# A change to a kernel

A Trainium2 kernel in raw Bass. Each change is traced through the code before it is run; then its result is given, and at the end why.

## The inputs

The reference program's inputs, by name, type and shape:

~~~text
x: float32 [2, 2048, 512]
ctx_1024: float32 [2, 128, 512]
mask_1xSxS2_ff0: float32 [1, 2048, 128]
L0_xattn_kernel_q: float32 [1, 1, 512, 512]
L0_xattn_kernel_k: float32 [1, 1, 512, 512]
L0_xattn_kernel_v: float32 [1, 1, 512, 512]
L0_xattn_bias_q: float32 [512]
L0_xattn_bias_k: float32 [512]
L0_xattn_bias_v: float32 [512]
L0_ffn_weight: float32 [512, 512]
L0_ffn_bias: float32 [512]
L1_xattn_W: float32 [512, 1024]
L1_xattn_b: float32 [512]
L1_ffn_Wg: float32 [512, 16]
L1_ffn_bg: float32 [16]
L1_ffn_w1: float32 [16, 512, 512]
L1_ffn_b1: float32 [16, 1]
L1_ffn_w2: float32 [16, 512, 512]
L1_ffn_b2: float32 [16, 1]
L1_ffn_w3: float32 [16, 512, 512]
L1_ffn_b3: float32 [16, 1]
~~~

## The kernel

This version passes the check below. Parts that the changes do not touch are left out, as marked.

~~~python
from collections import namedtuple
from contextlib import ExitStack
import numpy as np
import concourse.bass as bass
from concourse import mybir
F32 = mybir.dt.float32
F32R = mybir.dt.float32r
FP8 = mybir.dt.float8e4
U32 = mybir.dt.uint32
ALU = mybir.AluOpType
ACT = mybir.ActivationFunctionType
AX_X = mybir.AxisListType.X
P = 128
QBLK = 32
FP6_MAX = 7.5
FP6_TO_FP8 = 64.0
SCALE_FLOOR = 1e-30
LN_EPS = 1e-5
LOWEST = -3.0e38
def build(nc, io):
    B, S, D = io.x.shape
    KEYS = io.mask_t.shape[0]
    E = io.wg.shape[1]
    TOP = P
    C = D // P
    GRP = 4
    GT = GRP * P
    N = B * S // P
    G = N // GRP
    GB = G // B
    NB = D // QBLK
    SEG = G * E
    ROWS = B * E
    CB = B * KEYS
    assert D == 512 and KEYS == P and SEG == P and C == GRP and S % GT == 0
    ctx = ExitStack()
    sem_names = """
        c_ident c_misc c_ctx c_vbias c_late c_wq c_wk c_wv c_wf c_wc1 c_wc2
        a_set d_set g_set p_set d_chain g_chain
        p_av p_t1 p_t2 p_t3 p_t4 p_q p_f p_c p_s p_l
        d_x1 d_st1 d_st2 d_st3 d_st4 d_lo1 d_lo2 d_lo3 d_lo4 d_x2 d_x3 d_xs d_q8 d_amax d_s d_shi
        a_xn1 a_xc a_xn3 a_xn4 a_hi1 a_hi2 a_hi3 a_hi4 a_q a_s a_l
        g_r1 g_r2 g_r3 g_r4 g_x1b g_xd g_qlo g_x2b g_slo
        k_top k_cand k_sum k_exp k_tr k_out k_pos a_soft
        a_w d_w g_w p_tok a_thi d_tlo a_h d_hhi g_hlo p_h p_y d_y
    """.split()
    sm = namedtuple("Semaphores", sem_names)(*[ctx.enter_context(nc.semaphore(n)) for n in sem_names])
    XR = 10
    RAW = 3
    WR = 5
    sem_x = [ctx.enter_context(nc.semaphore(f"x_in{i}")) for i in range(XR)]
    sem_mask = [ctx.enter_context(nc.semaphore(f"mask_in{i}")) for i in range(2)]
    sem_seg = [ctx.enter_context(nc.semaphore(f"logits_out{i}")) for i in range(2)]
    sem_bn = [ctx.enter_context(nc.semaphore(f"sums{i}")) for i in range(4)]
    sem_x3 = [ctx.enter_context(nc.semaphore(f"x3_out{i}")) for i in range(2)]
    sem_xn4 = [ctx.enter_context(nc.semaphore(f"xn4_out{i}")) for i in range(2)]
    sem_raw = [ctx.enter_context(nc.semaphore(f"raw_in{i}")) for i in range(RAW)]
    sem_tok = [[ctx.enter_context(nc.semaphore(f"tok_in{i}{b}")) for b in range(B)] for i in range(2)]
    sem_add = [ctx.enter_context(nc.semaphore(f"added{b}")) for b in range(B)]
    top = [-(-nc.sbuf_base // 64) * 64]
    def place(name, shape, dt=F32, at=None):
        size = int(np.prod(shape[1:])) * mybir.dt.size(dt)
        off = top[0] if at is None else at
        if at is None:
            top[0] = off + -(-size // 32) * 32
        return nc.alloc_sbuf_tensor_at(name, shape, dt, offset=off)
    ident = place("ident", [P, P])
    segbase = place("segbase", [P, 1])
    bq = place("bq", [P, C])
    bk = place("bk", [P, C])
    bg = place("bg", [E, 1])
    eps_exp = place("minus_half", [P, 1])
    fbias = place("ffn_bias", [P, D])
    cbias = place("mix_bias", [P, B, D])
    at_seg = top[0]
    seg = place("seg_logits", [P, GT])
    b1 = place("b1", [P, E])
    b2 = place("b2", [P, E])
    b3 = place("b3", [P, E])
    slots = [12, 4, 4, 4]
# ... lines 81 to 127 left out
    KB = 1024
# ... lines 129 to 157 left out
    es = place("es", [ROWS, GB])
    w_raw = [place(f"w_raw{i}", [P, C, D]) for i in range(RAW)]
    w_h = [place(f"w_h{i}", [P, C, D], F32R) for i in range(WR)]
    w_l = [place(f"w_l{i}", [P, C, D], F32R) for i in range(WR)]
    tok = [place(f"tok{i}", [P, B, D]) for i in range(2)]
    tok_h, tok_l = place("tokT_h", [P, C, B * P], F32R), place("tokT_l", [P, C, B * P], F32R)
    h32 = [place(f"h32_{i}", [P, 2 * B * P]) for i in range(2)]
    h_h = [place(f"hT_h{i}", [P, C, B * P], F32R) for i in range(2)]
    h_l = [place(f"hT_l{i}", [P, C, B * P], F32R) for i in range(2)]
    y = [[place(f"y{i}{b}", [P, D]) for b in range(B)] for i in range(2)]
    assert top[0] <= nc.sbuf_usable_end, (top[0], nc.sbuf_usable_end)
    def banks(*names):
        return [ctx.enter_context(nc.psum_tensor(n, [P, GT], F32)) for n in names]
    ps = banks(*[f"bank{i}" for i in range(8)])
    ps_ta, ps_tb, ps_q, ps_av, ps_f, ps_c, ps_s = ps[0], ps[1], ps[2:4], ps[4], ps[5], ps[6], ps[7]
    ps_wf = (ps_ta, ps_av, ps_f, ps_c)
    ps_tok, ps_hid, ps_y = ps[0:2], ps[2:6], ps[6:8]
    def chunked(w):
        return w.rearrange("(c p) n -> p c n", p=P)
    def rows_on_all(v, n):
        return v.rearrange("(a n) -> a n", a=1).to_broadcast([P, n])
    def link(eng, ins, sem, chain):
        chain[0] += 1
        ins.then_inc(sem, 1)
        eng.wait_ge(sem, chain[0])
    def three_passes(pe, out, pairs):
        last = None
        n = 0
        for a_h, a_l, b_h, b_l in pairs:
            for a, b in ((a_h, b_h), (a_h, b_l), (a_l, b_h)):
                last = pe.matmul(out, a, b, start=(n == 0), stop=(n == 3 * len(pairs) - 1))
                n += 1
        return last
    def four_transposes(pe, bank, src):
        for c in range(C):
            last = pe.transpose(bank[:, c * P:(c + 1) * P], src[:, c * P:(c + 1) * P], ident[:, :])
        return last
    def blocks(t):
        return t.rearrange("p (n k) -> p n k", k=QBLK)
    def spread(s, n):
        return s.unsqueeze(2).to_broadcast([P, n, QBLK])
    def in4(bank):
        return bank[:, :].rearrange("p (c t) -> p c t", c=C)
    def batch(k):
        return k // (N // B)
    def cols(j):
        return slice((j % GRP) * P, (j % GRP + 1) * P)
    LAST = N + 3
    def valid(j):
        return 0 <= j < N
    def q_of(n):
        return n // GRP, n % GRP, n
    def q_units(k):
        n = k + GRP + 1
        return q_of(n) if n < N else None
    def scores_of(k):
        g = (k + 1) // GRP
        return g if (k + 1) % GRP == 0 and 0 <= g < G else None
    def logits_of(k):
        g = (k - 6) // GRP
        return g if (k - 6) % GRP == 0 and 0 <= g < G else None
    def counts(order):
        at = {what: n + 1 for n, what in enumerate(order.split())}
        at["all"] = len(order.split())
        return at
    A = counts("wq ctx wk wv k k wc2 cm wf wf wf wf wc1")
    V = counts("wq ctx wk wg mean k k wf8 v v wf wf wf wf cm wc2 bias bias")
    T = counts("k k v v wf wf wf wf mix mix")
    GS = counts("half wv wf wc1")
    order = [(0, 0), (0, 1)]
    for e in range(1, E):
        order += [(e, 0), (e - 1, 2), (e, 1)]
    order += [(E - 1, 2)]
    when = {w: i for i, w in enumerate(order)}
    on_pool = [i < 4 or i % 3 == 2 for i in range(len(order))]
    lo_count = [sum(1 for n in range(i + 1) if on_pool[n] == on_pool[i]) for i in range(len(order))]
    AHEAD = 3
    def lo_done(eng, i):
        eng.wait_ge(sm.g_w if on_pool[i] else sm.d_w, lo_count[i])
    def phase1_over(eng):
        eng.wait_ge(sm.p_c, N)
        eng.wait_ge(sm.p_l, G)
        eng.wait_ge(sm.d_x3, N)
        eng.wait_ge(sm.a_l, G)
        for s in range(2):
            eng.wait_ge(sem_x3[s], 16 * (N // 2))
            eng.wait_ge(sem_xn4[s], 16 * (N // 2))
            eng.wait_ge(sem_seg[s], 16 * (G // 2))
    def setup_over(eng):
        eng.wait_ge(sm.a_set, A["all"])
        eng.wait_ge(sm.d_set, V["all"])
        eng.wait_ge(sm.p_set, T["all"])
    def w1_split(eng):
        eng.wait_ge(sm.g_set, GS["all"])
    def used(eng, i):
        e, layer = order[i]
        if layer == 2:
            eng.wait_ge(sm.p_y, B * (e + 1))
        else:
            eng.wait_ge(sm.p_h, 4 * e + 2 * layer + 2)
    block = ctx.enter_context(nc.Block())
    @block.sync
    def _(sp):
        def load_x(j):
            if j >= XR:
                sp.wait_ge(sm.d_x1, j - XR + 1)
            sp.dma_start(x_in[j % XR][:, :], x_tiles[j]).then_inc(sem_x[j % XR], 16)
        def load_mask(g):
            if g >= 2:
                sp.wait_ge(sm.d_s, g - 1)
            s = (g % GB) * GT
            sp.dma_start(mask[g % 2][:, :], io.mask_t[:, s:s + GT]).then_inc(sem_mask[g % 2], 16)
# ... lines 270 to 300 left out
        sp.dma_start(bg[:, :], io.bg).then_inc(sm.c_late, 16)
        sp.dma_start(segbase[:, :], io.segbase).then_inc(sm.c_late, 16)
        sp.dma_start(fbias[:, :], rows_on_all(io.bf, D)).then_inc(sm.c_late, 16)
        for b in range(B):
            sp.dma_start(cbias[:, b, :], rows_on_all(io.bc, D)).then_inc(sm.c_late, 16)
        for dst, src in ((b1, io.b1), (b2, io.b2), (b3, io.b3)):
            sp.dma_start(dst[:, :], rows_on_all(src, E)).then_inc(sm.c_late, 16)
        for k in range(0, LAST + 1):
            if k + XR < N:
                load_x(k + XR)
            g = k // GRP
            if k % GRP == 0 and 1 < g + 1 < G:
                load_mask(g + 1)
            j = k - 3
            if valid(j):
                sp.wait_ge(sm.d_x3, j + 1)
                sp.dma_start(out_tiles[j], x3[j % 2][:, :]).then_inc(sem_x3[j % 2], 16)
                sp.wait_ge(sm.a_xn4, j + 1)
                sp.dma_start(xn4_tiles[j], xn4[j % 2][:, :]).then_inc(sem_xn4[j % 2], 16)
            g = logits_of(k - 1)
            if g is not None:
                sp.wait_ge(sm.a_l, g + 1)
                first = g // GB * E * GB + g % GB
                sp.dma_start(seg[first:first + (E - 1) * GB + 1:GB, :], lt[:, :]).then_inc(sem_seg[g % 2], 16)
        def load_raw(i):
            e, layer = order[i]
            if i >= RAW:
                sp.wait_ge(sm.a_w, i - RAW + 1)
                lo_done(sp, i - RAW)
            sp.dma_start(w_raw[i % RAW][:, :, :], chunked(io.w[layer][e])).then_inc(sem_raw[i % RAW], 16)
        phase1_over(sp)
        for i in range(RAW):
            load_raw(i)
        sp.wait_ge(sm.k_top, 1)
        sp.wait_ge(sm.a_soft, 1)
        sp.dma_start(cand[:, :, :], pack[:, :]).then_inc(sm.k_cand, 16)
        for i in range(RAW, len(order)):
            load_raw(i)
    @block.tensor
    def _(pe):
        def keep_warm(n, w, bank):
            for _ in range(n):
                pe.matmul(bank[:, :], w[:, 0, 0:P], w[:, 0, :], start=True, stop=True)
        def t1(j):
            pe.wait_ge(sm.a_xn1, j + 1)
            if j == 0:
                pe.wait_ge(sm.c_ident, 16)
            if j >= 10:
                pe.wait_ge(sm.d_lo2, j - 9)
            elif j >= 1:
                pe.wait_ge(sm.d_lo1, j)
            four_transposes(pe, ps_tb, xn1).then_inc(sm.p_t1, 1)
        def t4(j):
            pe.wait_ge(sm.a_xn4, j + 1)
            pe.wait_ge(sm.d_lo3, min(j + 2, N))
            if j >= 1:
                pe.wait_ge(sm.d_lo4, j)
            four_transposes(pe, ps_ta, xn4[j % 2]).then_inc(sm.p_t4, 1)
        def t2(j):
            pe.wait_ge(sm.g_xd, j + 1)
            pe.wait_ge(sm.d_lo1, min(j + 10, N))
            if j >= 1:
                pe.wait_ge(sm.d_lo2, j)
            four_transposes(pe, ps_tb, xd).then_inc(sm.p_t2, 1)
        def t3(j):
            pe.wait_ge(sm.a_xn3, j + 1)
            if j >= 2:
                pe.wait_ge(sm.d_lo4, j - 1)
            elif j >= 1:
                pe.wait_ge(sm.d_lo3, j)
            four_transposes(pe, ps_ta, xn3).then_inc(sm.p_t3, 1)
        def q_chunk(g, c, n):
            if n == 0:
                pe.wait_ge(sm.a_set, A["wq"])
                pe.wait_ge(sm.d_set, V["wq"])
            pe.wait_ge(sm.d_lo1, GRP * (g + 1))
            if n >= 2:
                pe.wait_ge(sm.a_q, n - 1)
            xh, xl = xT1[g % 2]
            e = slice(c * P, (c + 1) * P)
            three_passes(pe, ps_q[n % 2][:, :], [(wq_h[:, d, e], wq_l[:, d, e], xh[:, d, :], xl[:, d, :])
                                                 for d in range(C)]).then_inc(sm.p_q, 1)
        def scores(g):
            b = g // GB
            pe.wait_ge(sm.g_qlo, GRP * (g + 1))
            if g == 0:
                pe.wait_ge(sm.d_set, V["v"])
            pe.wait_ge(sm.a_s, g)
            pe.wait_ge(sm.a_l, max(0, g - 1))
            keys = slice(b * KEYS, (b + 1) * KEYS)
            three_passes(pe, ps_s[:, :], [(k_h[:, c, keys], k_l[:, c, keys], q_h[:, c, :], q_l[:, c, :])
                                          for c in range(C)]).then_inc(sm.p_s, 1)
        def attend(j):
            g, b = j // GRP, batch(j)
            pe.wait_ge(sm.g_slo, g + 1)
            pe.wait_ge(sm.d_x1, j)
            three_passes(pe, ps_av[:, :], [(s_h[:, cols(j)], s_l[:, cols(j)], v_h[:, b, :], v_l[:, b, :])])\
                .then_inc(sm.p_av, 1)
        def ffn(j):
            pe.wait_ge(sm.d_lo2, j + 1)
            pe.wait_ge(sm.d_x2, j)
            three_passes(pe, ps_f[:, :], [(xd_h[:, d, :], xd_l[:, d, :], wf_h[:, d, :], wf_l[:, d, :])
                                          for d in range(C)]).then_inc(sm.p_f, 1)
        def mix(j):
            pe.wait_ge(sm.d_lo3, j + 1)
            pe.wait_ge(sm.d_x3, j)
            three_passes(pe, ps_c[:, :], [(x3_h[:, d, :], x3_l[:, d, :], wc_h[:, d, :], wc_l[:, d, :])
                                          for d in range(C)]).then_inc(sm.p_c, 1)
        def logits(g):
            pe.wait_ge(sm.d_lo4, GRP * (g + 1))
            pe.wait_ge(sm.a_s, min(g + 2, G))
            pe.wait_ge(sm.a_l, g)
            three_passes(pe, ps_s[0:E, :], [(wg_h[:, d, :], wg_l[:, d, :], x4_h[:, d, :], x4_l[:, d, :])
                                            for d in range(C)]).then_inc(sm.p_l, 1)
        def keys():
            pe.wait_ge(sm.a_set, A["wk"])
            pe.wait_ge(sm.d_set, V["wk"])
            for c in range(C):
                e = slice(c * P, (c + 1) * P)
                out = (ps_av, ps_f)[c // 2][:, (c % 2) * CB:(c % 2 + 1) * CB]
                last = three_passes(pe, out, [(tw_h[:, d, e], tw_l[:, d, e], ctx_h[:, d, :], ctx_l[:, d, :])
                                              for d in range(C)])
                if c % 2:
                    last.then_inc(sm.p_set, 1)
        def values():
            pe.wait_ge(sm.a_set, A["wv"])
            pe.wait_ge(sm.g_set, GS["wv"])
            for b in range(B):
                keys = slice(b * KEYS, (b + 1) * KEYS)
                three_passes(pe, (ps_c, ps_s)[b][:, :],
                             [(ctx_h[:, d, keys], ctx_l[:, d, keys], wv_h[:, d, :], wv_l[:, d, :])
                              for d in range(C)]).then_inc(sm.p_set, 1)
        def ffn_weights():
            pe.wait_ge(sm.g_set, GS["wf"])
            pe.wait_ge(sm.d_set, V["v"])
            for kc in range(C):
                for oc in range(C):
                    last = pe.transpose(ps_wf[kc][:, oc * P:(oc + 1) * P],
                                        stage[3][:, oc, kc * P:(kc + 1) * P], ident[:, :])
                last.then_inc(sm.p_set, 1)
        def mean_mix():
            pe.wait_ge(sm.a_set, A["wc2"])
            pe.wait_ge(sm.d_set, V["wc2"])
            for b in range(B):
                three_passes(pe, (ps_av, ps_f)[b][:, :],
                             [(cm_h[:, d * B + b, :], cm_l[:, d * B + b, :], tw_h[:, d, :], tw_l[:, d, :])
                              for d in range(C)]).then_inc(sm.p_set, 1)
# ... lines 448 to 468 left out
        for k in range(LAST + 1):
# ... lines 470 to 481 left out
            if valid(k - 3):
                if not q_units(k):
                    pe.wait_ge(sm.a_q, N)
                    keep_warm(4 if valid(k) else 9, wq_h, ps_q[0])
                t4(k - 3)
            if valid(k):
                t2(k)
            if valid(k + 1):
                attend(k + 1)
            if valid(k - 2):
                mix(k - 2)
            if logits_of(k) is not None:
                if not valid(k):
                    keep_warm(6, wq_h, ps_q[0])
                logits(logits_of(k))
        phase1_over(pe)
        pe.wait_ge(sm.k_sum, 1)
        pe.transpose(ps[1][:, 0:ROWS], top_i[:, :], ident[0:ROWS, 0:ROWS]).then_inc(sm.k_tr, 1)
        pe.wait_ge(sm.k_out, 1)
        pe.transpose(ps[0][:, 0:ROWS], top_v[:, :], ident[0:ROWS, 0:ROWS]).then_inc(sm.k_tr, 1)
        def tokens(e):
            for b in range(B):
                pe.wait_ge(sem_tok[e % 2][b], 16 * (e // 2 + 1))
                if e == 0:
                    pe.wait_ge(sm.k_pos, 2)
                else:
                    pe.wait_ge(sm.d_tlo, B * (e - 1) + b + 1)
                four_transposes(pe, ps_tok[b], tok[e % 2][:, b, :]).then_inc(sm.p_tok, 1)
        def weights(i):
            pe.wait_ge(sm.a_w, i + 1)
            lo_done(pe, i)
            return w_h[i % WR], w_l[i % WR]
        def hidden(e, layer):
            i = when[(e, layer)]
            wh, wl = weights(i)
            if layer == 0:
                pe.wait_ge(sm.d_tlo, B * (e + 1))
                xh, xl = tok_h, tok_l
            else:
                pe.wait_ge(sm.g_hlo, 4 * e + 2)
                xh, xl = h_h[0], h_l[0]
            for pair in range(2):
                n = 4 * e + 2 * layer + pair
                if n >= 4:
                    pe.wait_ge(sm.a_h, n - 3)
                for o in range(2):
                    c = 2 * pair + o
                    f = slice(c * P, (c + 1) * P)
                    last = three_passes(pe, ps_hid[n % 4][:, o * B * P:(o + 1) * B * P],
                                        [(wh[:, d, f], wl[:, d, f], xh[:, d, :], xl[:, d, :]) for d in range(C)])
                last.then_inc(sm.p_h, 1)
        def outputs(e):
            i = when[(e, 2)]
            wh, wl = weights(i)
            pe.wait_ge(sm.g_hlo, 4 * e + 4)
            for b in range(B):
                n = B * e + b
                if e >= 1:
                    pe.wait_ge(sm.d_y, n - 1)
                t = slice(b * P, (b + 1) * P)
                three_passes(pe, ps_y[b][:, :], [(h_h[1][:, d, t], h_l[1][:, d, t], wh[:, d, :], wl[:, d, :])
                                                 for d in range(C)]).then_inc(sm.p_y, 1)
        wh, _ = weights(0)
        pe.wait_ge(sm.k_pos, 2)
        keep_warm(7, wh, ps_y[0])
        tokens(0)
        keep_warm(8, wh, ps_y[0])
        for e in range(E):
            hidden(e, 0)
            if e == 0:
                keep_warm(8, wh, ps_y[0])
            if e + 1 < E:
                tokens(e + 1)
            if e >= 1:
                outputs(e - 1)
            hidden(e, 1)
        pe.wait_ge(sm.a_h, 4 * E - 3)
        keep_warm(12, wh, ps_hid[0])
        outputs(E - 1)
    @block.scalar
    def _(act):
        def norm(which, j, src, dst, sem, g_sem):
            act.wait_ge(g_sem, j + 1)
            r = rstd[which]
            n = j % slots[which]
            act.activation(dst[:, :], src[:, :], ACT.Identity, bias=r[:, n, 2:3], scale=r[:, n, 1:2])\
                .then_inc(sem, 1)
        def hi(sem, dst, src):
            act.activation(dst, src, ACT.Copy).then_inc(sem, 1)
        def setup(what):
            if what == "wq":
# ... lines 573 to 580 left out
            if what == "k":
                act.wait_ge(sm.c_misc, CONSTS)
                kt = s32[:, :].rearrange("p (a t) -> p a t", a=2)
                for c in range(C):
# ... lines 585 to 587 left out
                    ins = act.activation(kt[:, c % 2, :], (ps_av, ps_f)[c // 2][:, (c % 2) * CB:(c % 2 + 1) * CB],
                                         ACT.Relu, bias=bk[:, c:c + 1])
                    if c % 2:
                        ins.then_inc(sm.a_set, 1)
# ... lines 592 to 610 left out
        def norm1(j):
            act.wait_ge(sm.p_t1, j)
            norm(0, j, x_in[j % XR], xn1, sm.a_xn1, sm.g_r1)
        def hi1(j):
            act.wait_ge(sm.p_t1, j + 1)
            act.wait_ge(sm.p_q, max(0, GRP * (j // GRP - 1)))
            hi(sm.a_hi1, xT1[j // GRP % 2][0][:, :, cols(j)], in4(ps_tb))
        def q_relu(g, c, n):
            if n == 0:
                act.wait_ge(sm.c_misc, CONSTS)
            act.wait_ge(sm.p_q, n + 1)
            if n >= 2:
                act.wait_ge(sm.g_qlo, n - 1)
            act.activation(q32[n % 2][:, :], ps_q[n % 2][:, :], ACT.Relu, bias=bq[:, c:c + 1])
            act.wait_ge(sm.p_s, g)
            act.activation(q_h[:, c, :], ps_q[n % 2][:, :], ACT.Relu, bias=bq[:, c:c + 1]).then_inc(sm.a_q, 1)
        def s_relu(g):
            act.wait_ge(sm.p_s, g + 1)
            act.wait_ge(sm.g_slo, g)
            if g == 0:
                act.wait_ge(sm.d_set, V["v"])
            act.activation(s32[:, :], ps_s[:, :], ACT.Relu, scale=float(D) ** -0.5).then_inc(sm.a_s, 1)
        norm1(0)
        hi1(0)
# ... lines 635 to 667 left out
        for k in range(LAST + 1):
# ... lines 669 to 671 left out
            if valid(j):
                act.wait_ge(sm.d_st2, j + 1)
                act.wait_ge(sm.d_q8, j)
                act.activation(xc[:, :], x1[j % 2][:, :], ACT.Identity, bias=mv[1][:, j % 4, 0:1], scale=-1.0)\
                    .then_inc(sm.a_xc, 1)
            j = k - 2
# ... lines 678 to 682 left out
            if g is not None:
# ... lines 684 to 686 left out
                if g >= 1:
                    act.wait_ge(sem_seg[(g - 1) % 2], 16 * ((g - 1) // 2 + 1))
                act.activation(lt[:, :], ps_s[0:E, :], ACT.Identity, bias=bg[:, 0:1]).then_inc(sm.a_l, 1)
            j = k + 9
            if valid(j):
# ... lines 692 to 716 left out
                norm(2, j, x2[j % 2], xn3, sm.a_xn3, sm.g_r3)
            j = k + 10
            if valid(j):
                norm1(j)
        phase1_over(act)
        def split_hi(i):
            act.wait_ge(sem_raw[i % RAW], 16 * (i // RAW + 1))
            if i >= WR:
                used(act, i - WR)
            hi(sm.a_w, w_h[i % WR][:, :, :], w_raw[i % RAW][:, :, :])
        act.wait_ge(sm.k_exp, 1)
        act.activation(exps[:, :], seg[:, :], ACT.Exp, bias=negm[:, 0:1], accum_out=pack[:, 2 * TOP:2 * TOP + 1])\
            .then_inc(sm.a_soft, 1)
        for i in range(AHEAD):
            split_hi(i)
        act.wait_ge(sm.k_exp, 2)
        act.activation(eg[:, :], cand[:, :, 0], ACT.Exp, bias=gmax[:, 1:2]).then_inc(sm.a_soft, 1)
        act.wait_ge(sm.k_exp, 3)
        act.activation(ge[1][:, 0:TOP], top_v[:, :], ACT.Exp, bias=gmax[:, 1:2]).then_inc(sm.a_soft, 1)
        def token_hi(e):
            for b in range(B):
                act.wait_ge(sm.p_tok, B * e + b + 1)
                act.wait_ge(sm.p_h, max(0, 4 * (e - 1) + 2))
                hi(sm.a_thi, tok_h[:, :, b * P:(b + 1) * P], in4(ps_tok[b]))
        def relu(e, layer, pair):
            n = 4 * e + 2 * layer + pair
            act.wait_ge(sm.p_h, n + 1)
            if n >= 2:
                act.wait_ge(sm.g_hlo, n - 1)
            act.activation(h32[n % 2][:, :], ps_hid[n % 4][:, :], ACT.Relu, bias=(b1, b2)[layer][:, e:e + 1])\
                .then_inc(sm.a_h, 1)
        token_hi(0)
        nxt = AHEAD
        for e in range(E):
            if nxt < len(order):
                split_hi(nxt)
                nxt += 1
            relu(e, 0, 0)
            relu(e, 0, 1)
            if e + 1 < E:
                token_hi(e + 1)
            for _ in range(2):
                if nxt < len(order) and e > 0:
                    split_hi(nxt)
                    nxt += 1
            relu(e, 1, 0)
            relu(e, 1, 1)
        assert nxt == len(order)
    @block.vector
    def _(dve):
        chain = [0]
        def then(ins):
            link(dve, ins, sm.d_chain, chain)
        bn_count = [0] * 4
        def sums(which, j, src):
            dve.bn_stats(bn6[which][:, j % 2, :], src[:, :]).then_inc(sem_bn[which], 1)
            bn_count[which] += 1
        def mean_var(which, j, sem):
            dve.wait_ge(sem_bn[which], bn_count[which])
            dve.bn_aggr(mv[which][:, j % slots[which], :], bn6[which][:, j % 2, :]).then_inc(sem, 1)
        def stats(which, j, src, sem):
            sums(which, j, src)
            mean_var(which, j, sem)
        def lo(sem, dst, src, hi_part):
            dve.tensor_tensor(dst, src, hi_part, ALU.subtract).then_inc(sem, 1)
        def quantise_scales(am, r75, sc, rec):
            then(dve.tensor_scalar(sc, am, r75, SCALE_FLOOR, ALU.mult, ALU.max))
            then(dve.reciprocal(rec, sc))
        def setup(what):
            if what == "wg":
                dve.wait_ge(sm.c_misc, CONSTS)
                then(dve.tensor_copy(wg_h[:, :, :], wg_raw[:, :, :]))
                lo(sm.d_set, wg_l[:, :, :], wg_raw[:, :, :], wg_h[:, :, :])
            if what == "wq":
                dve.wait_ge(sm.a_set, A["wq"])
                lo(sm.d_set, wq_l[:, :, :], stage[0][:, :, :], wq_h[:, :, :])
            if what == "ctx":
                dve.wait_ge(sm.a_set, A["ctx"])
                lo(sm.d_set, ctx_l[:, :, :], ctx_raw[:, :, :], ctx_h[:, :, :])
            if what == "wk":
                dve.wait_ge(sm.a_set, A["wk"])
                lo(sm.d_set, tw_l[:, :, :], stage[1][:, :, :], tw_h[:, :, :])
            if what == "k":
                kt = s32[:, :].rearrange("p (a t) -> p a t", a=2)
                for h in range(2):
                    dve.wait_ge(sm.a_set, A["k"] - 1 + h)
                    then(dve.tensor_copy(k_h[:, 2 * h:2 * h + 2, :], kt))
                    lo(sm.d_set, k_l[:, 2 * h:2 * h + 2, :], kt, k_h[:, 2 * h:2 * h + 2, :])
            if what == "v":
                dve.wait_ge(sm.c_vbias, 16)
                for b in range(B):
# ... lines 808 to 811 left out
                    then(dve.tensor_copy(v_h[:, b, :], s32[:, :]))
                    lo(sm.d_set, v_l[:, b, :], s32[:, :], v_h[:, b, :])
            if what == "wf8":
                dve.wait_ge(sm.c_wf, 16)
# ... lines 816 to 824 left out
            if what == "wf":
                for kc in range(C):
                    dve.wait_ge(sm.a_set, A["wf"] - C + 1 + kc)
                    lo(sm.d_set, wf_l[:, kc, :], ps_wf[kc][:, :], wf_h[:, kc, :])
            if what == "mean":
                then(dve.tensor_reduce(cmean[:, :], ctx_raw[:, :, :].rearrange("p c (b t) -> p (c b) t", b=B),
                                       AX_X, ALU.add))
                dve.tensor_scalar(cmean[:, :], cmean[:, :], 1.0 / KEYS, None, ALU.mult).then_inc(sm.d_set, 1)
            if what == "cm":
                dve.wait_ge(sm.a_set, A["cm"])
                lo(sm.d_set, cm_l[:, :, :], cmean[:, :].unsqueeze(2).to_broadcast([P, C * B, P]), cm_h[:, :, :])
            if what == "wc2":
                dve.wait_ge(sm.a_set, A["wc2"])
                lo(sm.d_set, tw_l[:, :, :], stage[1][:, :, :], tw_h[:, :, :])
            if what == "bias":
                dve.wait_ge(sm.c_late, LATE)
                for b in range(B):
# ... lines 842 to 844 left out
        def stats1(j):
            dve.wait_ge(sem_x[j % XR], 16 * (j // XR + 1))
            stats(0, j, x_in[j % XR], sm.d_st1)
        def lo1(j):
            i = j // GRP % 2
            dve.wait_ge(sm.a_hi1, j + 1)
            lo(sm.d_lo1, xT1[i][1][:, :, cols(j)], in4(ps_tb), xT1[i][0][:, :, cols(j)])
        def s_mask(g):
            dve.wait_ge(sm.a_s, g + 1)
            dve.wait_ge(sem_mask[g % 2], 16 * (g // 2 + 1))
            dve.tensor_tensor(s32[:, :], s32[:, :], mask[g % 2][:, :], ALU.add).then_inc(sm.d_s, 1)
            dve.wait_ge(sm.d_s, g + 1)
            dve.wait_ge(sm.p_av, GRP * g)
            dve.tensor_copy(s_h[:, :], s32[:, :]).then_inc(sm.d_shi, 1)
# ... lines 859 to 888 left out
        stats1(9)
        setup("bias")
        setup_over(dve)
        for k in range(LAST + 1):
# ... lines 893 to 935 left out
            if valid(j):
                dve.wait_ge(sm.a_hi3, j + 1)
                lo(sm.d_lo3, x3_l[:, :, :], in4(ps_ta), x3_h[:, :, :])
            j = k + 9
            if valid(j):
# ... lines 941 to 955 left out
            if valid(k - 3):
                j = k - 3
                dve.wait_ge(sm.a_hi4, j + 1)
                lo(sm.d_lo4, x4_l[:, :, cols(j)], in4(ps_ta), x4_h[:, :, cols(j)])
            j = k + 10
            if valid(j):
                mean_var(0, j, sm.d_st1)
            if valid(k):
                dve.wait_ge(sm.a_hi2, k + 1)
                lo(sm.d_lo2, xd_l[:, :, :], in4(ps_tb), xd_h[:, :, :])
        phase1_over(dve)
        last = seg
        for r in range(TOP // 8):
            now = seg if r == 0 else left[r % 3]
            eight = pack[:, 8 * r:8 * r + 8]
            chain[0] += 1
# ... lines 972 to 977 left out
            if r + 1 < TOP // 8:
                then(dve.match_replace(left[(r + 1) % 3][:, :], eight, now[:, :], LOWEST))
            else:
                then(dve.max_index(pos[:, 8 * r:8 * r + 8], eight, now[:, :]))
            last = now
# ... lines 983 to 986 left out
        def put(ins):
            chain[0] += 1
            ins.then_inc(sm.d_chain, 1)
            return chain[0]
        def need(n):
            dve.wait_ge(sm.d_chain, n)
# ... lines 993 to 1000 left out
        while reach:
            def half(t, h, s=reach):
                return t[:, :].rearrange("p (n h s) -> p n h s", h=2, s=s)[:, :, h, :]
            def part(t, s=reach):
                return t[:, 0:TOP].rearrange("p (n s) -> p n s", s=s)
            a, b, c, d = lv[now], li[now], lv[1 - now], li[1 - now]
            stages.append(Stage(half(a, 0), half(a, 1), half(b, 0), half(b, 1),
                                half(c, 0), half(d, 0), half(c, 1), half(d, 1), part))
            now = 1 - now
            reach //= 2
# ... lines 1011 to 1013 left out
        values_done = ids_done = chain[0]
        for i in range(len(stages) + 1):
            v = stages[i] if i < len(stages) else None
            w = stages[i - 1] if i >= 1 else None
            if v:
                need(values_done)
# ... lines 1020 to 1026 left out
                values_done = put(dve.tensor_tensor(v.high_v, v.va, v.vb, ALU.max))
            if w:
                need(minus)
                times = put(dve.tensor_tensor(step, was_a, step, ALU.mult))
            if v and v.low_v is not None:
                values_done = put(dve.tensor_tensor(v.low_v, v.va, v.vb, ALU.min))
            if w:
                need(times)
                if w.low_i is not None:
                    put(dve.tensor_tensor(w.low_i, w.ia, step, ALU.subtract))
                ids_done = put(dve.tensor_tensor(w.high_i, w.ib, step, ALU.add))
            if i == len(stages) - 1:
                need(values_done)
                dve.tensor_copy(gmax[:, 2:3], gmax[:, 1:2]).then_inc(sm.k_exp, 1)
        need(ids_done)
        dve.wait_ge(sm.a_soft, 2)
        dve.tensor_tensor(es[:, :], eg[:, :], cand[:, :, 2 * TOP], ALU.mult).then_inc(sm.k_sum, 1)
        dve.wait_ge(sm.k_sum, 1)
        then(dve.tensor_reduce(gmax[:, 2:3], es[:, :], AX_X, ALU.add))
        then(dve.reciprocal(gmax[:, 3:4], gmax[:, 2:3]))
        dve.wait_ge(sm.k_tr, 1)
        dve.tensor_copy(ids[:, :], ps[1][:, 0:ROWS]).then_inc(sm.k_pos, 1)
        dve.wait_ge(sm.a_soft, 3)
        dve.tensor_scalar(top_v[:, :], ge[1][:, 0:TOP], gmax[:, 3:4], None, ALU.mult).then_inc(sm.k_out, 1)
        dve.wait_ge(sm.k_tr, 2)
        dve.tensor_copy(vals[:, :], ps[0][:, 0:ROWS]).then_inc(sm.k_pos, 1)
        dve.wait_ge(sm.k_pos, 2)
        def split_lo(i):
            if on_pool[i]:
                return
            dve.wait_ge(sm.a_w, i + 1)
            lo(sm.d_w, w_l[i % WR][:, :, :], w_raw[i % RAW][:, :, :], w_h[i % WR][:, :, :])
        def token_lo(e):
            for b in range(B):
                t = slice(b * P, (b + 1) * P)
                dve.wait_ge(sm.a_thi, B * e + b + 1)
                lo(sm.d_tlo, tok_l[:, :, t], in4(ps_tok[b]), tok_h[:, :, t])
        def hidden_hi(e, layer, pair):
            n = 4 * e + 2 * layer + pair
            dve.wait_ge(sm.a_h, n + 1)
            if layer == 0:
                dve.wait_ge(sm.p_h, 4 * e)
            else:
                dve.wait_ge(sm.p_y, B * e)
            src = h32[n % 2][:, :].rearrange("p (a t) -> p a t", a=2)
            dve.tensor_copy(h_h[layer][:, 2 * pair:2 * pair + 2, :], src).then_inc(sm.d_hhi, 1)
        def weighted(e, b):
            dve.wait_ge(sm.p_y, B * e + b + 1)
            if e >= 2:
                dve.wait_ge(sem_add[b], 16 * (e - 1))
            dve.tensor_scalar(y[e % 2][b][:, :], ps_y[b][:, :], b3[:, e:e + 1], vals[:, b * E + e:b * E + e + 1],
                              ALU.add, ALU.mult).then_inc(sm.d_y, 1)
        token_lo(0)
        nxt = AHEAD
        for i in range(nxt):
            split_lo(i)
        for e in range(E):
            if nxt < len(order):
                split_lo(nxt)
                nxt += 1
            hidden_hi(e, 0, 0)
            hidden_hi(e, 0, 1)
            if e + 1 < E:
                token_lo(e + 1)
            for n in range(2):
                if nxt < len(order) and e > 0:
                    split_lo(nxt)
                    nxt += 1
                if e >= 1:
                    weighted(e - 1, n)
            hidden_hi(e, 1, 0)
            hidden_hi(e, 1, 1)
        for b in range(B):
            weighted(E - 1, b)
    @block.gpsimd
    def _(pool):
        chain = [0]
        def then(ins):
            link(pool, ins, sm.g_chain, chain)
        def rstd_of(which, j, d_sem, sem):
            r, m = rstd[which][:, j % slots[which], :], mv[which][:, j % slots[which], :]
            pool.wait_ge(d_sem, j + 1)
            then(pool.tensor_scalar(r[:, 0:1], m[:, 1:2], LN_EPS, None, ALU.add))
            then(pool.tensor_tensor(r[:, 1:2], r[:, 0:1], eps_exp[:, :], ALU.pow))
            if which == 1:
                pool.tensor_scalar(r[:, 2:3], r[:, 1:2], 1.0 / FP6_MAX, None, ALU.mult).then_inc(sem, 1)
            else:
                pool.tensor_scalar(r[:, 2:3], m[:, 0:1], r[:, 1:2], -1.0, ALU.mult, ALU.mult).then_inc(sem, 1)
        def lo(sem, dst, src, hi_part):
            pool.tensor_tensor(dst, src, hi_part, ALU.subtract).then_inc(sem, 1)
        pool.memset(eps_exp[:, :], -0.5).then_inc(sm.g_set, 1)
        pool.wait_ge(sm.g_set, GS["half"])
        def q_lo(g, c, n):
            pool.wait_ge(sm.a_q, n + 1)
            lo(sm.g_qlo, q_l[:, c, :], q32[n % 2][:, :], q_h[:, c, :])
        def s_lo(g):
            pool.wait_ge(sm.d_shi, g + 1)
            lo(sm.g_slo, s_l[:, :], s32[:, :], s_h[:, :])
        def rstd1(j):
            rstd_of(0, j, sm.d_st1, sm.g_r1)
# ... lines 1127 to 1134 left out
        pool.wait_ge(sm.a_set, A["wv"])
        lo(sm.g_set, wv_l[:, :, :], stage[2][:, :, :], wv_h[:, :, :])
        q_lo(*q_of(1))
        rstd1(7)
# ... lines 1139 to 1148 left out
        pool.wait_ge(sm.p_set, T["wf"])
        lo(sm.g_set, wc_l[:, :, :], stage[0][:, :, :], wc_h[:, :, :])
        q_lo(*q_of(4))
        setup_over(pool)
        for k in range(LAST + 1):
            if valid(k):
                rstd_of(1, k, sm.d_st2, sm.g_r2)
            if valid(k - 2):
                j = k - 2
                pool.wait_ge(sm.a_xn3, j + 1)
                pool.tensor_tensor(x2[j % 2][:, :], x2[j % 2][:, :], cbias[:, batch(j), :], ALU.add)\
                    .then_inc(sm.g_x2b, 1)
            if valid(k - 3):
                rstd_of(3, k - 3, sm.d_st4, sm.g_r4)
            if valid(k):
                pool.wait_ge(sm.d_xs, k + 1)
                then(pool.tensor_scalar(xs64[:, :], xs[:, :], FP6_TO_FP8, None, ALU.mult))
                pool.wait_ge(sm.d_q8, k + 1)
                pool.wait_ge(sm.p_t2, k)
                pool.tensor_tensor(blocks(xd[:, :]), blocks(q8[:, :]), spread(xs64[:, :], NB), ALU.mult)\
                    .then_inc(sm.g_xd, 1)
            if valid(k):
                pool.wait_ge(sm.a_xc, k + 1)
                pool.tensor_tensor(x1[k % 2][:, :], x1[k % 2][:, :], fbias[:, :], ALU.add).then_inc(sm.g_x1b, 1)
            if valid(k - 1):
                rstd_of(2, k - 1, sm.d_st3, sm.g_r3)
            g = scores_of(k)
            if g is not None:
                s_lo(g)
            if q_units(k):
                q_lo(*q_units(k))
            if valid(k + 10):
                rstd_of(0, k + 10, sm.d_st1, sm.g_r1)
        phase1_over(pool)
        def split_lo(i):
            if on_pool[i]:
                pool.wait_ge(sm.a_w, i + 1)
                lo(sm.g_w, w_l[i % WR][:, :, :], w_raw[i % RAW][:, :, :], w_h[i % WR][:, :, :])
        def gather(e):
            if e >= 2:
                pool.wait_ge(sm.p_tok, B * (e - 1))
            for b in range(B):
                r = b * E + e
                pool.indirect_dma_start(
                    out=tok[e % 2][:, b, :], out_offset=None, in_=io.xn4,
                    in_offset=bass.IndirectOffsetOnAxis(ap=ids[:, r:r + 1], axis=0),
                ).then_inc(sem_tok[e % 2][b], 16)
        def hidden_lo(e, layer, pair):
            n = 4 * e + 2 * layer + pair
            pool.wait_ge(sm.d_hhi, n + 1)
            src = h32[n % 2][:, :].rearrange("p (a t) -> p a t", a=2)
            part = slice(2 * pair, 2 * pair + 2)
            lo(sm.g_hlo, h_l[layer][:, part, :], src, h_h[layer][:, part, :])
        def add(e):
            for b in range(B):
                r = b * E + e
                pool.wait_ge(sm.d_y, B * e + b + 1)
                if e >= 1:
                    pool.wait_ge(sem_add[b], 16 * e)
                pool.indirect_dma_start(
                    out=out_rows, out_offset=bass.IndirectOffsetOnAxis(ap=ids[:, r:r + 1], axis=0),
                    in_=y[e % 2][b][:, :], in_offset=None, compute_op=ALU.add,
                ).then_inc(sem_add[b], 16)
        out_rows = io.out.rearrange("b s d -> (b s) d")
        for i in range(AHEAD):
            split_lo(i)
        pool.wait_ge(sm.k_pos, 1)
        gather(0)
        gather(1)
        nxt = AHEAD
        for e in range(E):
            if nxt < len(order):
                split_lo(nxt)
                nxt += 1
            hidden_lo(e, 0, 0)
            hidden_lo(e, 0, 1)
            if e + 2 < E:
                gather(e + 2)
            for n in range(2):
                if nxt < len(order) and e > 0:
                    split_lo(nxt)
                    nxt += 1
            if e >= 1:
                add(e - 1)
            hidden_lo(e, 1, 0)
            hidden_lo(e, 1, 1)
        add(E - 1)
        for b in range(B):
            pool.wait_ge(sem_add[b], 16 * E)
    ctx.close()
INPUTS = [
    ("x", "x", None),
    ("ctx_t", "ctx_1024", lambda a: a.reshape(-1, a.shape[-1]).T),
    ("mask_t", "mask_1xSxS2_ff0", lambda a: a[0].T),
    ("wq", "L0_xattn_kernel_q", lambda a: a[0, 0]),
    ("wk", "L0_xattn_kernel_k", lambda a: a[0, 0]),
    ("wv", "L0_xattn_kernel_v", lambda a: a[0, 0]),
    ("bq", "L0_xattn_bias_q", lambda a: a.reshape(-1, P).T),
    ("bk", "L0_xattn_bias_k", lambda a: a.reshape(-1, P).T),
    ("bv", "L0_xattn_bias_v", None),
    ("wf", "L0_ffn_weight", None),
    ("bf", "L0_ffn_bias", None),
    ("wc_t", "L1_xattn_W", lambda a: a.T),
    ("bc", "L1_xattn_b", None),
    ("wg", "L1_ffn_Wg", None),
    ("bg", "L1_ffn_bg", lambda a: a.reshape(-1, 1)),
    ("w1", "L1_ffn_w1", None),
    ("b1", "L1_ffn_b1", lambda a: a[:, 0]),
    ("w2", "L1_ffn_w2", None),
    ("b2", "L1_ffn_b2", lambda a: a[:, 0]),
    ("w3", "L1_ffn_w3", None),
    ("b3", "L1_ffn_b3", lambda a: a[:, 0]),
]
CONSTS = 16 * 3
LATE = 16 * 8
def kernel(**inputs):
# ... lines 1265 to 1268 left out
    for name, of, layout in INPUTS:
        a = np.asarray(inputs[of])
        arrays[name] = np.ascontiguousarray(layout(a) if layout else a)
    arrays["ident"] = np.eye(P, dtype=np.float32)
    p = np.arange(P)
    arrays["segbase"] = (p // 64 * 2048 + p % 4 * 512).astype(np.float32).reshape(P, 1)
    for name, a in arrays.items():
        io[name] = nc.dram_tensor(name, a.shape, mybir.dt.from_np(a.dtype), kind="ExternalInput").ap()
    shape = arrays["x"].shape
    io["w"] = [io["w1"], io["w2"], io["w3"]]
    io["out"] = nc.dram_tensor("out", shape, F32, kind="ExternalOutput").ap()
    io["xn4"] = nc.dram_tensor("xn4", (shape[0] * shape[1], shape[2]), F32, kind="Internal").ap()
    build(nc, namedtuple("Arrays", list(io))(*io.values()))
    r = run_bass_kernel_spmd(nc, [arrays], core_ids=[0])
    return r.results[0]["out"]
~~~

## The check

Each version is built for the chip and then run in the instruction-level simulator with its race detector on. The run must end, and the outputs must be finite and agree with the reference within bounds. A version can fail by a data race, a semaphore race, a deadlock, NaN or inf, wrong values, a read of memory that it has not written, or a refusal by the build. The simulator fills memory that was never written with NaN and refuses most reads of bytes that still belong to an earlier tile.

## Change 1, to the kernel above

~~~diff
--- before.py
+++ after.py
@@ -42,7 +42,7 @@
         a_xn1 a_xc a_xn3 a_xn4 a_hi1 a_hi2 a_hi3 a_hi4 a_q a_s a_l
         g_r1 g_r2 g_r3 g_r4 g_x1b g_xd g_qlo g_x2b g_slo
         k_top k_cand k_sum k_exp k_tr k_out k_pos a_soft
-        a_w d_w g_w p_tok a_thi d_tlo a_h d_hhi g_hlo p_h p_y d_y
+        a_w d_w p_tok a_thi d_tlo a_h d_hlo p_h p_y d_y
     """.split()
     sm = namedtuple("Semaphores", sem_names)(*[ctx.enter_context(nc.semaphore(n)) for n in sem_names])
     XR = 10
@@ -229,11 +229,7 @@
         order += [(e, 0), (e - 1, 2), (e, 1)]
     order += [(E - 1, 2)]
     when = {w: i for i, w in enumerate(order)}
-    on_pool = [i < 4 or i % 3 == 2 for i in range(len(order))]
-    lo_count = [sum(1 for n in range(i + 1) if on_pool[n] == on_pool[i]) for i in range(len(order))]
     AHEAD = 3
-    def lo_done(eng, i):
-        eng.wait_ge(sm.g_w if on_pool[i] else sm.d_w, lo_count[i])
     def phase1_over(eng):
         eng.wait_ge(sm.p_c, N)
         eng.wait_ge(sm.p_l, G)
@@ -326,7 +322,7 @@
             e, layer = order[i]
             if i >= RAW:
                 sp.wait_ge(sm.a_w, i - RAW + 1)
-                lo_done(sp, i - RAW)
+                sp.wait_ge(sm.d_w, i - RAW + 1)
             sp.dma_start(w_raw[i % RAW][:, :, :], chunked(io.w[layer][e])).then_inc(sem_raw[i % RAW], 16)
         phase1_over(sp)
         for i in range(RAW):
@@ -509,7 +505,7 @@
                 four_transposes(pe, ps_tok[b], tok[e % 2][:, b, :]).then_inc(sm.p_tok, 1)
         def weights(i):
             pe.wait_ge(sm.a_w, i + 1)
-            lo_done(pe, i)
+            pe.wait_ge(sm.d_w, i + 1)
             return w_h[i % WR], w_l[i % WR]
         def hidden(e, layer):
             i = when[(e, layer)]
@@ -518,7 +514,7 @@
                 pe.wait_ge(sm.d_tlo, B * (e + 1))
                 xh, xl = tok_h, tok_l
             else:
-                pe.wait_ge(sm.g_hlo, 4 * e + 2)
+                pe.wait_ge(sm.d_hlo, 4 * e + 2)
                 xh, xl = h_h[0], h_l[0]
             for pair in range(2):
                 n = 4 * e + 2 * layer + pair
@@ -533,7 +529,7 @@
         def outputs(e):
             i = when[(e, 2)]
             wh, wl = weights(i)
-            pe.wait_ge(sm.g_hlo, 4 * e + 4)
+            pe.wait_ge(sm.d_hlo, 4 * e + 4)
             for b in range(B):
                 n = B * e + b
                 if e >= 1:
@@ -742,9 +738,15 @@
             n = 4 * e + 2 * layer + pair
             act.wait_ge(sm.p_h, n + 1)
             if n >= 2:
-                act.wait_ge(sm.g_hlo, n - 1)
-            act.activation(h32[n % 2][:, :], ps_hid[n % 4][:, :], ACT.Relu, bias=(b1, b2)[layer][:, e:e + 1])\
-                .then_inc(sm.a_h, 1)
+                act.wait_ge(sm.d_hlo, n - 1)
+            bias = (b1, b2)[layer][:, e:e + 1]
+            act.activation(h32[n % 2][:, :], ps_hid[n % 4][:, :], ACT.Relu, bias=bias)
+            if layer == 0:
+                act.wait_ge(sm.p_h, 4 * e)
+            else:
+                act.wait_ge(sm.p_y, B * e)
+            src = ps_hid[n % 4][:, :].rearrange("p (a t) -> p a t", a=2)
+            act.activation(h_h[layer][:, 2 * pair:2 * pair + 2, :], src, ACT.Relu, bias=bias).then_inc(sm.a_h, 1)
         token_hi(0)
         nxt = AHEAD
         for e in range(E):
@@ -1052,8 +1054,6 @@
         dve.tensor_copy(vals[:, :], ps[0][:, 0:ROWS]).then_inc(sm.k_pos, 1)
         dve.wait_ge(sm.k_pos, 2)
         def split_lo(i):
-            if on_pool[i]:
-                return
             dve.wait_ge(sm.a_w, i + 1)
             lo(sm.d_w, w_l[i % WR][:, :, :], w_raw[i % RAW][:, :, :], w_h[i % WR][:, :, :])
         def token_lo(e):
@@ -1061,15 +1061,12 @@
                 t = slice(b * P, (b + 1) * P)
                 dve.wait_ge(sm.a_thi, B * e + b + 1)
                 lo(sm.d_tlo, tok_l[:, :, t], in4(ps_tok[b]), tok_h[:, :, t])
-        def hidden_hi(e, layer, pair):
+        def hidden_lo(e, layer, pair):
             n = 4 * e + 2 * layer + pair
             dve.wait_ge(sm.a_h, n + 1)
-            if layer == 0:
-                dve.wait_ge(sm.p_h, 4 * e)
-            else:
-                dve.wait_ge(sm.p_y, B * e)
             src = h32[n % 2][:, :].rearrange("p (a t) -> p a t", a=2)
-            dve.tensor_copy(h_h[layer][:, 2 * pair:2 * pair + 2, :], src).then_inc(sm.d_hhi, 1)
+            part = slice(2 * pair, 2 * pair + 2)
+            lo(sm.d_hlo, h_l[layer][:, part, :], src, h_h[layer][:, part, :])
         def weighted(e, b):
             dve.wait_ge(sm.p_y, B * e + b + 1)
             if e >= 2:
@@ -1084,8 +1081,8 @@
             if nxt < len(order):
                 split_lo(nxt)
                 nxt += 1
-            hidden_hi(e, 0, 0)
-            hidden_hi(e, 0, 1)
+            hidden_lo(e, 0, 0)
+            hidden_lo(e, 0, 1)
             if e + 1 < E:
                 token_lo(e + 1)
             for n in range(2):
@@ -1094,8 +1091,8 @@
                     nxt += 1
                 if e >= 1:
                     weighted(e - 1, n)
-            hidden_hi(e, 1, 0)
-            hidden_hi(e, 1, 1)
+            hidden_lo(e, 1, 0)
+            hidden_lo(e, 1, 1)
         for b in range(B):
             weighted(E - 1, b)
     @block.gpsimd
@@ -1180,10 +1177,6 @@
             if valid(k + 10):
                 rstd_of(0, k + 10, sm.d_st1, sm.g_r1)
         phase1_over(pool)
-        def split_lo(i):
-            if on_pool[i]:
-                pool.wait_ge(sm.a_w, i + 1)
-                lo(sm.g_w, w_l[i % WR][:, :, :], w_raw[i % RAW][:, :, :], w_h[i % WR][:, :, :])
         def gather(e):
             if e >= 2:
                 pool.wait_ge(sm.p_tok, B * (e - 1))
@@ -1193,12 +1186,6 @@
                     out=tok[e % 2][:, b, :], out_offset=None, in_=io.xn4,
                     in_offset=bass.IndirectOffsetOnAxis(ap=ids[:, r:r + 1], axis=0),
                 ).then_inc(sem_tok[e % 2][b], 16)
-        def hidden_lo(e, layer, pair):
-            n = 4 * e + 2 * layer + pair
-            pool.wait_ge(sm.d_hhi, n + 1)
-            src = h32[n % 2][:, :].rearrange("p (a t) -> p a t", a=2)
-            part = slice(2 * pair, 2 * pair + 2)
-            lo(sm.g_hlo, h_l[layer][:, part, :], src, h_h[layer][:, part, :])
         def add(e):
             for b in range(B):
                 r = b * E + e
@@ -1210,28 +1197,14 @@
                     in_=y[e % 2][b][:, :], in_offset=None, compute_op=ALU.add,
                 ).then_inc(sem_add[b], 16)
         out_rows = io.out.rearrange("b s d -> (b s) d")
-        for i in range(AHEAD):
-            split_lo(i)
         pool.wait_ge(sm.k_pos, 1)
         gather(0)
         gather(1)
-        nxt = AHEAD
         for e in range(E):
-            if nxt < len(order):
-                split_lo(nxt)
-                nxt += 1
-            hidden_lo(e, 0, 0)
-            hidden_lo(e, 0, 1)
             if e + 2 < E:
                 gather(e + 2)
-            for n in range(2):
-                if nxt < len(order) and e > 0:
-                    split_lo(nxt)
-                    nxt += 1
             if e >= 1:
                 add(e - 1)
-            hidden_lo(e, 1, 0)
-            hidden_lo(e, 1, 1)
         add(E - 1)
         for b in range(B):
             pool.wait_ge(sem_add[b], 16 * E)
~~~

### Trace

1. The diff, in order.
 - Semaphore names: `g_w`, `d_hhi` and `g_hlo` go, and `d_hlo` comes.
 - `on_pool`, `lo_count` and `lo_done` go. The Sync loader now waits `d_w >= i - RAW + 1` before refilling `w_raw`.
 - PE `weights(i)` waits `a_w` and `d_w` at `i + 1`. `hidden(e, 1)` and `outputs(e)` wait `d_hlo` in place of `g_hlo`.
 - ACT `relu` writes `h32`, then also `h_h` from `ps_hid`, and `a_h` moves to the second write.
 - DVE `split_lo` takes every index. `hidden_hi` becomes `hidden_lo`, writing `h_l` and incrementing `d_hlo`.
 - GpSimd loses `split_lo`, `hidden_lo` and their calls, and keeps `gather` and `add`.

2. Names. Does any printed line still use a removed name? `g_w` was incremented only in the Pool `split_lo` and read in `lo_done`; `d_hhi` and `g_hlo` were used in the hidden functions, `relu`, `hidden` and `outputs`. All of these are edited. The omitted ranges cannot be checked for the names, but they lie in setup, phase 1 and the top-k section.

3. `d_w` counts. `split_lo` on DVE runs 0, 1, 2, then one index at e=0 and three per later e. With `len(order)` = 2 + 3(E-1) + 1 = 3E, the calls reach 3 + 1 + 3(E-1) = 3E+1, cut to 3E by the guard. Index i therefore gives `d_w` = i+1, the number that `weights(i)` and the loader wait for. Did anything else increment `d_w` before? In the old code index 4 was the first on DVE, with `lo_count[4]` = 1, so its value came from `split_lo` alone. The numbers are consistent.

4. `relu` on ACT, data hazards.
 - The first activation writes `h32[n % 2]` with no increment; the second writes `h_h` and increments `a_h`. DVE `hidden_lo` waits `a_h >= n + 1` and reads both. The Trainium skill states that the ScalarE queue is strict FIFO, and the kernel's `q_relu` has the same shape (`q32`, a wait, then `q_h` with `a_q`). The two activations write different buffers, so there is no read-after-write between them.
 - Reuse of `h32`: `act.wait_ge(sm.d_hlo, n - 1)` means hidden index n-2 has been subtracted. For n=2 the value is 1, which is index 0, the same slot. Closed.
 - Reuse of `h_h[0]` at e=1: `p_h >= 4` means hidden(0, 1) has read it, and the DVE read of index 0 is covered by `d_hlo >= 3` at n=4. Reuse of `h_h[1]` at e=1 waits `p_y >= B`, that is outputs(0), which PE issues before hidden(1, 1). Closed.
 - `h_l` is written by DVE after `a_h >= n + 1`, and that increment follows the `p_h` or `p_y` wait on ACT, so PE has finished with the old `h_l`.
 - PE refills `ps_hid[n % 4]` after `a_h >= n - 3`, which now covers both reads of index n-4.

5. Operands. The second activation reads PSUM as `[P, 2, 256]` fp32 and writes SBUF F32R in the same shape with a `[P, 1]` bias. ScalarE may read PSUM. DVE subtracts two SBUF tensors, which is legal for VectorE. `h_h` is now relu in F32R straight from the bank, and `h32` minus it is the same remainder as before.

6. `w_raw`, `w_h` and `w_l` reuse. `split_hi(i)` for i >= 5 waits `used(act, i - WR)`; PE used that weight only after `d_w`, so the DVE read is done too. `split_lo(i)` writes `w_l[i % WR]` after `a_w >= i + 1`. At i=5: `used` names `order[0]` = (0, 0), `p_h >= 2`. Closed.

7. Start of phase 2, run by hand across the engines. Which engine now supplies `d_w >= 1`, and what does it wait for first?
 - PE, after the two top-k transposes: `wh, _ = weights(0)`, which is `pe.wait_ge(sm.a_w, 1)` and `pe.wait_ge(sm.d_w, 1)`. Only then come `pe.wait_ge(sm.k_pos, 2)`, `keep_warm(7, ...)` and `tokens(0)`.
 - ACT: the Exp, `split_hi(0..2)` giving `a_w` = 3, two more Exp, then `token_hi(0)`, which waits `p_tok >= 1`.
 - DVE: `dve.wait_ge(sm.k_pos, 2)`, then `token_lo(0)`, and only after it `nxt = AHEAD` with `for i in range(nxt): split_lo(i)`. These lines lie between hunks and are unchanged.
 - `token_lo(0)` with b=0 waits `a_thi >= 1`. The increment comes from ACT `token_hi(0)`, which needs `p_tok >= 1`, which comes from PE `tokens(0)`.
 
8. The chain closes on itself. PE waits for `d_w >= 1` (value 0). DVE would raise it in `split_lo(0)` but stands in `token_lo(0)` on `a_thi` (value 0). ACT stands in `token_hi(0)` on `p_tok` (value 0). PE would raise `p_tok` in `tokens(0)`, which is behind `weights(0)`. Could something outside raise one of them? In the old code indices 0 to 3 were `on_pool` because of `i < 4`, and GpSimd split them before `k_pos`, so `weights(0)` met `g_w >= 1` without DVE. That block is removed. Printed increments of `p_tok` are only in `tokens`, of `a_thi` only in `token_hi`. Each queue runs its waits in program order, so nothing behind the stuck instruction can pass it.

9. Other engines at that point: Sync has loaded indices 0 to 2 and waits `d_w >= 1` for index 3. GpSimd passes `k_pos`, issues both gathers and stops in `add(0)` on `d_y`. None feeds the cycle.

10. Weighing. The data hazards in steps 4 and 6 close. The cycle of steps 7 and 8 holds on every schedule, since it depends only on program order of three queues, and it comes before any phase-2 matmul result exists. The forecast is a hang after the top-k section, with PE, ACT and DVE waiting on each other.

Verdict before the run: it deadlocks (chance of passing: 2 in 100).

### Result

The version deadlocked.

~~~text
DeadlockException: Deadlock detected!
simulate(): machine quiescent with 17 timeline(s) still parked — deadlock:
  core 0 I-10782: parked on SemWait { wait: SyncWait { sync_type: semaphore, id: 173, ant_name: Some("p_tok"), wait_mode: sem_ge_imm, wait_value: Some(2), wait_reg: None }, receive_overhead_ns: 8 }
  core 0 I-3369: parked on SemWait { wait: SyncWait { sync_type: semaphore, id: 172, ant_name: Some("d_w"), wait_mode: sem_ge_imm, wait_value: Some(1), wait_reg: None }, receive_overhead_ns: 12 }
  core 0 I-459: parked on SemWait { wait: SyncWait { sync_type: semaphore, id: 172, ant_name: Some("d_w"), wait_mode: sem_ge_imm, wait_value: Some(1), wait_reg: None }, receive_overhead_ns: 0 }
  core 0 I-6820: parked on SemWait { wait: SyncWait { sync_type: semaphore, id: 173, ant_name: Some("p_tok"), wait_mode: sem_ge_imm, wait_value: Some(1), wait_reg: None }, receive_overhead_ns: 4 }
  core 0 I-9196: parked on SemWait { wait: SyncWait { sync_type: semaphore, id: 174, ant_name: Some("a_thi"), wait_mode: sem_ge_imm, wait_value: Some(1), wait_reg: None }, receive_overhead_ns: 7 }
[cut]
~~~

## Trying a fix

Steps 7 and 8 found this cycle: DVE `token_lo(0)` waits for `a_thi` 1, ACT `token_hi(0)` for `p_tok` 1, PE `weights(0)` for `d_w` 1. Sync also wants `d_w` 1; GpSimd's `p_tok` 2 is `gather(2)`. The rest is cut. DVE must split first.

~~~diff
--- before.py
+++ after.py
@@ -1074,8 +1074,8 @@
             dve.tensor_scalar(y[e % 2][b][:, :], ps_y[b][:, :], b3[:, e:e + 1], vals[:, b * E + e:b * E + e + 1],
                               ALU.add, ALU.mult).then_inc(sm.d_y, 1)
-        token_lo(0)
         nxt = AHEAD
         for i in range(nxt):
             split_lo(i)
+        token_lo(0)
         for e in range(E):
             if nxt < len(order):
~~~

The three splits need only `a_w` 1 to 3, which ACT supplies before `token_hi(0)`. They bring `d_w` to 3, so PE reaches `tokens(0)` and Sync refills the ring. No count changes. A later cycle could have been hidden, but at e=1 and e=2 each split waits only on earlier matmuls and loads, and the `h_h`, `h_l` and `h32` reuse waits hold. The remaining risk is the new relu writes, never yet run. Chance of passing: 93 in 100.

The patched version passed the check.

The pass confirms that the `d_w` cycle was the only fault that this check meets. It also bears out the two-write `relu` and `hidden_lo` on DVE in the simulator; the patched version was not run on a chip. The patch cures the fault and keeps the whole change. It gives up starting `token_lo(0)` ahead of the three splits on DVE. By the printed code, calling `tokens(0)` before `weights(0)` on PE would also break the cycle, at the cost of the warm-up before it; that was not run.

## Why change 1 failed

The rule comes from the code: each queue meets its waits in program order, so a wait must not stand before the work that its own increment depends on. In the passing kernel the low parts of indices 0 to 2 were made on the Pool before its `k_pos` wait, and they needed only `a_w`.

A chip would hang as well (not run); the Trainium skill's page "Debugging Trainium Hangs" lists unsatisfiable semaphore waits as a cause.

The trace in hindsight. The forecast before the first run was right, and steps 7 and 8 decided it by following `d_w`, `a_thi` and `p_tok` round three queues.

Step 8 has a false number: "indices 0 to 3 were `on_pool` because of `i < 4`, and GpSimd split them before `k_pos`". With `AHEAD = 3` only 0 to 2 came before `k_pos`; index 3 came in the e=0 loop.

Step 9 is false where it says that GpSimd "stops in `add(0)` on `d_y`". At e=0 it calls `gather(2)` first, which waits for `p_tok` at `B * 1`; `add(0)` comes at e=1.

The patched version keeps the changed `relu` and `hidden_lo` and passed, which agrees with steps 4 to 6 as far as the simulator tests them. Step 2 left open whether a removed name stood in a left-out line; the patched version was built and ran to the end, so no such use remained.

To carry over. When work that feeds an early wait moves to another engine's queue, list what stands before it on the new queue and check whether any of those waits depends, directly or through other queues, on work that stands behind the early wait.
